# A change to a kernel

A Trainium2 kernel in raw Bass. Each change is traced through the code before it is run; then its result is given, and at the end why.

## The inputs

The reference program's inputs, by name, type and shape:

~~~text
x: float32 [625, 1024]
src: int32 [20625]
dst: int32 [20625]
edge_type_8: int32 [20625]
L0_gnn_weight: float32 [8, 1024, 1024]
L0_gnn_root: float32 [1024, 1024]
L0_gnn_bias: float32 [1024]
L0_gnn_w_gate: float32 [2048, 1024]
L0_gnn_b_gate: float32 [1024]
L0_ffn_weight_int8: int8 [1024, 1024]
L0_ffn_weight_scale: float32 [1024, 1]
L0_ffn_bias: float32 [1024]
L1_gnn_W: float32 [1024, 1024]
L1_gnn_b: float32 [1024]
L1_ffn_router_w: float32 [1024, 8]
L1_ffn_w1: float32 [8, 1024, 256]
L1_ffn_b1: float32 [8, 256]
L1_ffn_w2: float32 [8, 256, 1024]
L1_ffn_b2: float32 [8, 1024]
L1_ffn_sw1: float32 [1024, 256]
L1_ffn_sb1: float32 [256]
L1_ffn_sw2: float32 [256, 1024]
L1_ffn_sb2: float32 [1024]
~~~

## The kernel

This version passes the check below. Parts that the changes do not touch are left out, as marked.

~~~python
from contextlib import ExitStack
import numpy as np
import concourse.bass as bass
from concourse import mybir
F32 = mybir.dt.float32
F32R = mybir.dt.float32r
BF16 = mybir.dt.bfloat16
I32 = mybir.dt.int32
I8 = mybir.dt.int8
ALU = mybir.AluOpType
ACT = mybir.ActivationFunctionType
AX = mybir.AxisListType.X
N, D, R, E = 625, 1024, 8, 20625
P, C = 125, 5
NPAD = 626
HV = ((0, 314), (314, 312))
HX = D + 2
TH = HX // 3
RI = R * N
TILES = 164
TG = 4
HR = 112
NG = TILES // TG
# ... lines 24 to 27 left out
HC = CAP // 2
# ... lines 29 to 33 left out
RT = 10
SW = 2048
NHE = 8
NB = 8
WINDOWS = (0, 2, 4, 6)
SOLE = 10
ROWS = [[(slice(0, 128), c * P, 128)] for c in range(C - 1)] + [[(slice(0, 112), 500, 112), (slice(112, P), 612, 13)]]
HALF = (slice(0, 512), slice(512, D))
# ... lines 42 to 47 stand in the diff
    def up(self, *events):
        self.n += self.step
        for ev in events:
            self.value_of[ev] = (self.sem, self.n)
        return self.sem, self.step
class Waiter:
    def __init__(self, e):
        self.e, self.had = e, {}
    def wait_ge(self, sem, value):
        if self.had.get(id(sem), 0) < value:
            self.had[id(sem)] = value
            self.e.wait_ge(sem, value)
# ... lines 60 to 68 left out
class Banks:
    def __init__(self):
# ... lines 71 to 81 stand in the diff
        return b, old
    def drop(self, *names):
        for name in names:
            del self.held[name]
def gnn_ffn_kernel(nc, x, src, dst, typ, w_root, w_rel, w_gate, w_gnn, w_e1, w_e2, w_s1, w_s2, w_int8,
# ... lines 87 to 94 left out
    with ExitStack() as ctx:
        def sb(name, shape, dt, where=ctx):
            return where.enter_context(nc.sbuf_tensor(name, shape, dt))
        phx = ExitStack()
# ... lines 99 to 125 left out
        xTh = sb("xTh", [128, 8, NPAD], F32R)
        xTl = sb("xTl", [128, 8, NPAD], F32R)
# ... lines 128 to 140 stand in the diff
        identb = sb("identb", [128, 128], BF16)
# ... lines 142 to 155 left out
        rw = sb("rw", [128, 8, 8], F32)
# ... lines 157 to 162 stand in the diff
        Atot128 = sb("Atot", [128, C, N], F32, ph1)
        sb("hole1", [128, NHE * 514 - C * N], F32, ph1)
# ... lines 165 to 167 left out
        sb("hole2", [P, 9851 - NHE * 514 - C * N - 1024 - N], F32, ph1)
        Ar128 = sb("Ar", [128, 2, C, N], F32R, ph1)
# ... lines 170 to 175 stand in the diff
        kc = sb("kc", [128, TILES], F32, ph0)
        KR = sb("KR", [128, 4, TG * 128], F32, ph0)
        EQ = sb("EQ", [128, TG, TG * 128], BF16, ph0)
        later = sb("later", [128, (2 * TG - 1) * 128], BF16, ph0)
        cnt = sb("cnt", [128, TILES], F32, ph0)
        kd1 = sb("kd1", [128, TILES], F32, ph0)
# ... lines 182 to 187 stand in the diff
        uTl = sb("uTl", [128, 8, NPAD], F32R, ph3)
        sb("hole3", [P, 2 * C * D - 16 * NPAD], F32, ph3)
        X128 = sb("X", [128, C, D], F32, ph3)
        ph3.close()
        U, AT, BA, BB, Atot, Ar, X = (t[0:P] for t in (U128, AT128, BA128, BB128, Atot128, Ar128, X128))
# ... lines 193 to 215 left out
        def count(name, step=1):
            counts.append(Count(ctx.enter_context(nc.semaphore(name)), value_of, step))
            return counts[-1]
        def at(*event):
            return value_of[event] if known else value_of.get(event, (None, 0))
        product = count("products_done")
        a_hi, v_lo = count("act_high_parts"), count("dve_low_parts")
        a_row, v_row, p_row = count("act_done"), count("dve_done"), count("pool_done")
# ... lines 224 to 230 stand in the diff
        d_zero, d_slot = [count(f"adj_zeroed{i}", 16) for i in range(2)], count("slots_zeroed", 16)
# ... lines 232 to 235 left out
        d_he = [count(f"h_out{i}", 16) for i in range(NHE)]
# ... lines 237 to 242 left out
        d_sc = count("slots_filled", 16)
# ... lines 244 to 261 stand in the diff
        for hf in range(2):
# ... lines 263 to 269 left out
        for n in range(8):
# ... lines 271 to 273 left out
            if n == 6:
                group(w_e1[7], 128, *[("e1", 7, t) for t in range(4)])
# ... lines 276 to 295 stand in the diff
                e.copy(h, s).then_inc(*a_hi.up(*[("hi", t) for t in step(i)]))
                i = step(i)[-1] + 1
            split[0] = i
        def low_parts(e, on, to, split):
            i = split[0]
            while i < len(tiles) and step(i)[-1] < to:
                s, h, l = places(i)
                on.wait_ge(*at("hi", i))
                e.tensor_tensor(l, s, h.bitcast(F32), ALU.subtract).then_inc(*v_lo.up(*[("lo", t) for t in step(i)]))
                i = step(i)[-1] + 1
            split[0] = i
# ... lines 307 to 310 left out
        for a in range(0, NS * D // 128, 1534):
# ... lines 312 to 317 stand in the diff
        hs_stat = lambda k, c: (hsh[:, k, c * P:(c + 1) * P], hsl[:, k, c * P:(c + 1) * P])
# ... lines 319 to 328 left out
        own_tile = lambda j, hf: len(tiles) + 2 * j + hf
# ... lines 330 to 352 stand in the diff
            rows_in(U128, 0, d_x[0], ("x", 0))
# ... lines 354 to 359 left out
            on.wait_ge(*at("loaded", 0))
            rows_in(U128, 3, d_x[3], ("x", 3))
# ... lines 362 to 374 stand in the diff
                    on.wait_ge(*at("keys out"))
                    for kg in range(4):
                        e.dma_start(KR[:, kg, :], keyflat[kg * TG * 128:(kg + 1) * TG * 128].partition_broadcast(128)).then_inc(
# ... lines 378 to 428 left out
        def tensor(e, on):
            def turn(name, c, source, *ready):
                for q in range(2):
# ... lines 432 to 435 left out
                    for j in range(4):
                        k = 4 * q + j
# ... lines 438 to 453 stand in the diff
                        for ev in (*ready, *(old if k == 0 else ())):
                            on.wait_ge(*at(*ev))
                        ins = three(b, first + k, stat(k, c), k == 0, k == K - 1)
                        if k == K - 1:
                            ins.then_inc(*product.up((*name, c), *([("used", first + k)] if c == C - 1 else [])))
                        elif c == C - 1:
                            ins.then_inc(*product.up(("used", first + k)))
                banks.drop(*[(*name, c) for c in range(C)])
            def by_chunk(name, first, K, stat, freed, ready, between, middle):
                took = [banks.take((*name, c), freed(c)) for c in range(C)]
                for c, (b, old) in enumerate(took):
                    for k in range(K):
                        on.wait_ge(*at("lo", first + k))
                        for ev in (*ready(c), *(old if k == 0 else ())):
                            on.wait_ge(*at(*ev))
                        ins = three(b, first + k, stat(k, c), k == 0, k == K - 1)
                        if k == K - 1:
                            ins.then_inc(*product.up((*name, c), *([("used", first + k)] if c == C - 1 else [])))
                        elif c == C - 1:
                            ins.then_inc(*product.up(("used", first + k)))
                        if k == K // 2:
                            middle(c)
                    between(c)
            def end_chunks(name):
                banks.drop(*[(*name, c) for c in range(C)])
# ... lines 479 to 481 left out
            def keys_turned(c):
                if c == 1:
                    b, freed = banks.take(("keys",), ("key columns",))
                    for g in range(2):
                        on.wait_ge(*at("key rows"))
                        for ev in freed:
                            on.wait_ge(*at(*ev))
# ... lines 489 to 502 stand in the diff
# ... lines 503 to 529 left out
            took = [banks.take(("many", i)) for i in range(7)]
# ... lines 531 to 534 left out
            def gate_part(hf, k, c, b, old):
# ... lines 536 to 542 left out
                done = ([("gate", hf, c)] if k == 15 else []) + ([("used", i)] if c == C - 1 else [])
# ... lines 544 to 676 left out
                expert_in(n, (0,), tile["e1", n, 0], xeh[:, n % 2], xel[:, n % 2], (("xel", n, 1, 1),), lambda f, v: ("hm", n, f, v), True)
# ... lines 678 to 682 left out
                        i = tile["e2", n, hf, k]
# ... lines 684 to 827 left out
        def rest_products(e, on, freed):
# ... lines 829 to 839 left out
                    ins.then_inc(*g_pe.up(("g products", hf, k)))
# ... lines 841 to 847 stand in the diff
                e.activation(sm[:, 0, c:c + 1], mv[:, c, 1:2], ACT.Sqrt, bias=epst[:, 0:1]).then_inc(*a_row.up((name, "root", c)))
# ... lines 849 to 861 left out
            def pads(name, *ready):
                for t in (uTh, uTl):
                    for ev in ready:
                        on.wait_ge(*at(*ev))
                    e.activation(t[:, :, N:NPAD], onesf[:, 0:8].unsqueeze(2), ACT.Copy, scale=0.0).then_inc(*a_row.up((name,)))
            def key_rows(g):
                on.wait_ge(*at("equal", g - 4))
                e.dma_start(KR[:, g % 4, :], keyflat[g * TG * 128:(g + 1) * TG * 128].partition_broadcast(128)).then_inc(*d_kr[g % 4].up(("kr", g)))
            def adjacency_copy(r):
# ... lines 871 to 876 stand in the diff
                e.copy(ar_flat(r % 2), acb[r % 2]).then_inc(*a_row.up(("adj", r)))
            on.wait_ge(*at("eps"))
            e.activation(sm[:, 7, 0:1], epst[:], ACT.Sqrt).then_inc(*a_row.up(("table",)))
# ... lines 880 to 890 left out
            for c in range(2, C):
# ... lines 892 to 926 stand in the diff
                if q == 0 and 0 < r < R - 1:
                    adjacency_copy(r + 1)
            for ic in range(C):
                on.wait_ge(*at("adj turned", ic))
                e.copy(AT[:, ic, 0:4 * P], ps[0:P, banks.of["adj turn", ic, 0], 0:4 * P]).then_inc(*a_out.up(("at", ic, 0)))
# ... lines 932 to 957 left out
                on.wait_ge(*at("used", tile["gate", 1, 7]))
# ... lines 959 to 1021 left out
                    highs(tile["e1", n, t] + RT)
# ... lines 1023 to 1025 left out
                    highs(tile["e2", n, t // 2, t % 2] + RT)
# ... lines 1027 to 1072 left out
            for c in range(1, C):
                g = gathered[2 * c + 1]
                on.wait_ge(*at("back", 2 * c + 1))
                on.wait_ge(*at("comb"))
# ... lines 1077 to 1083 stand in the diff
                e.bn_stats(st[:, c, hf, :], source[:, c, HALF[hf]]).then_inc(*v_row.up((name, "stat", c, hf)))
            def begin(name, c):
                on.wait_ge(*at(name, "stat", c, 0))
                on.wait_ge(*at(name, "stat", c, 1))
# ... lines 1088 to 1118 left out
            def key_window(g):
                cols = slice(g * TG, (g + 1) * TG)
# ... lines 1121 to 1172 left out
            on.wait_ge(*at("n1", "f", C - 1))
            e.tensor_tensor(norm1[:, 0, :].unsqueeze(2), mv[:, :, 0:1], sm[:, 3, :].unsqueeze(2), ALU.mult).then_inc(*v_row.up(("first shift",)))
            e.tensor_scalar(norm1[:, 1, :], sm[:, 3, :], -1.0, None, ALU.mult).then_inc(*v_row.up())
            e.tensor_scalar(norm1[:, 2, :], sm[:, 3, :], 1.0, None, ALU.add).then_inc(*v_row.up())
# ... lines 1177 to 1200 stand in the diff
                if q == 0:
                    e.tensor_scalar(cn[:, r, c:c + 1], ps[0:P, b, 0:1], 1.0, None, ALU.max).then_inc(*v_out.up(("numbers", r, c)))
# ... lines 1203 to 1333 left out
                on.wait_ge(*at("used", tile["gate", 1, 7]))
# ... lines 1335 to 1418 left out
                    e.scalar_tensor_tensor(out=X[:, c, HALF[hf]], in0=ps[0:P, banks.of["sum", c, hf], :], scalar=deg[:, 3, c:c + 1], in1=X[:, c, HALF[hf]],
                                           op0=ALU.mult, op1=ALU.add).then_inc(*v_out.up(("x3", c, hf)))
# ... lines 1421 to 1493 left out
            e.tensor_reduce(sif[0:P], sv[:].rearrange("p k c n -> p (k c) n"), AX, ALU.add).then_inc(*v_row.up(("slot",)))
# ... lines 1495 to 1552 left out
                    lows(tile["e1", n, t] + RT)
# ... lines 1554 to 1556 left out
                    lows(tile["e2", n, t // 2, t % 2] + RT)
# ... lines 1558 to 1668 left out
        def pool(e, on):
# ... lines 1670 to 1701 left out
            for g in range(NG):
                to = adder(g)
# ... lines 1704 to 1714 left out
            def total(r):
                arf = ar_flat(r % 2).bitcast(F32)
                on.wait_ge(*at("adj", r))
                if r == 0:
                    on.wait_ge(*at("slot zero"))
                    for hf in range(2):
                        for c in range(C):
                            on.wait_ge(*at("h_out", R - 1, hf, c))
# ... lines 1723 to 1725 left out
                    e.tensor_tensor(flat, flat, arf, ALU.add).then_inc(*p_row.up(("total", r)))
# ... lines 1727 to 1732 stand in the diff
            for r in range(R):
# ... lines 1734 to 1757 left out
            e.iota(BA[:, 0:CAP], pattern=[[1, CAP]], base=NS7, channel_multiplier=0, **loose).then_inc(*p_row.up(("slot numbers",)))
            for c in range(C):
                for k in range(2):
# ... lines 1761 to 1766 stand in the diff
                    q, row = xe_row(n, j)
# ... lines 1768 to 1784 left out
        def many_pool(e, on):
            for ev in many_starts:
                on.wait_ge(*at(*ev))
            for r in range(R):
# ... lines 1789 to 1794 left out
                before = None
                for hf in range(2):
                    for way in (5, 6):
                        for k in range(C):
# ... lines 1799 to 1803 left out
                            before = ("f spread", r, hf, way, k)
# ... lines 1805 to 1856 left out
    def up(w):
        return w.reshape(-1, 8, 128, 256).transpose(0, 2, 1, 3).reshape(-1, 128, 2048)
# ... lines 1859 to 1887 left out
~~~

## The check

Each version is built for the chip and then run in the instruction-level simulator with its race detector on. The run must end, and the outputs must be finite and agree with the reference within bounds. A version can fail by a data race, a semaphore race, a deadlock, NaN or inf, wrong values, a read of memory that it has not written, or a refusal by the build. The simulator fills memory that was never written with NaN and refuses most reads of bytes that still belong to an earlier tile. The race detector takes semaphore waits and drains, with what follows from them, as order. Queue order serves between TensorE's matmuls and transposes, except in the row-tile case below; on another engine it does not order a compute instruction's write after an earlier compute instruction's read, whatever the distance. It also counts as data races, when nothing orders them, two engines on one PSUM bank and 32-partition quadrant, reads included; two matmuls from different row tiles of one tiling mode into one bank and quadrant; and two Pool instructions in which different Q7 cores both read or both write the same 16 partitions, the cores being counted from each operand's start partition. A wait on an engine's compute instruction covers its earlier compute instructions. Most reads of SBUF or PSUM bytes last written under another tensor's name are refused, padding included.

## Change 1, to the kernel above

~~~diff
--- before.py
+++ after.py
@@ -42,6 +42,12 @@
 LV = ((0, 250), (250, 124), (374, 252))
 LATE = [(R - 2, 0), (R - 1, 0), (R - 2, 1), (R - 2, 2), (R - 1, 1), (R - 1, 2)]
 ORDER = [(r, q) for r in range(R - 2) for q in range(3)] + LATE
+UNITS = [*range(1, R + 1), 0]
+FAST = (6, 7, 8)
+KINDS = ("b11", "t2", "t3", "t1", "t4", "b21", "b22")
+FL = 4 * len(KINDS)
+KEYS_IN_FAST = (3, 10, 17, 24)
+S_AT = 3
 class Count:
     def __init__(self, sem, value_of, step=1):
         self.sem, self.value_of, self.step, self.n = sem, value_of, step, 0
@@ -71,11 +77,14 @@
         self.clear()
     def clear(self):
         self.turn, self.held, self.freed, self.of = 0, {}, [()] * NB, {}
-    def take(self, name, *freed):
-        while self.turn % NB in self.held.values():
-            self.turn += 1
-        b = self.turn % NB
-        self.turn += 1
+    def take(self, name, *freed, where=None):
+        if where is None:
+            while self.turn % NB in self.held.values():
+                self.turn += 1
+            where = self.turn % NB
+        assert where not in self.held.values()
+        b = where
+        self.turn = where + 1
         self.held[name] = self.of[name] = b
         old = self.freed[b]
         self.freed[b] = freed or old
@@ -128,13 +137,20 @@
         norm1 = sb("norm1", [P, 4, C], F32)
         rc = sb("rc", [P, R, C], F32)
         sb("holex", [128, 2 * C * D - 16 * NPAD - (4 + R) * C], F32)
+        Sx = sb("Sx", [128, 10, 4, P], F32R, phx)
+        phx.close()
         U128 = sb("U", [128, C, D], F32)
         stage = sb("stage", [128, 2, SW], F32)
         rh = sb("rh", [128, RT, 512], F32R)
         rl = sb("rl", [128, RT, 512], F32R)
         EOs = sb("EOs", [HC, 3, D], F32, phx)
         phx.close()
+        stageC = sb("stageC", [128, SW], F32, phx)
+        V2 = sb("V2", [128, 2, 512], F32, phx)
+        phx.close()
         AT128 = sb("AT", [128, C, N], F32R)
+        stageE = sb("stageE", [128, SW], F32, phx)
+        phx.close()
         BA128 = sb("BA", [128, D], F32)
         BB128 = sb("BB", [128, D], F32)
         ident = sb("ident", [128, 128], F32)
@@ -157,6 +173,8 @@
         rwh = sb("rwh", [128, 8, 8], F32R)
         rwl = sb("rwl", [128, 8, 8], F32R)
         b1s = sb("b1s", [128, 9, 2], F32)
+        V3 = sb("V3", [128, 2, 512], F32, phx)
+        phx.close()
         W8a = sb("W8a", [128, 4, D // 4], I32)
         ps = ctx.enter_context(nc.psum_tensor("ps", [128, NB, 512], F32))
         ph1 = ExitStack()
@@ -170,6 +188,8 @@
         ph1.close()
         ph0 = ExitStack()
         He = sb("He", [128, NHE, 514], F32, ph0)
+        V5 = sb("V5", [128, 512], F32, phx)
+        phx.close()
         er = [sb(f"er{i}", [128, 2, 128], I32, ph0) for i in range(3)]
         kr0 = sb("kr0", [HR, 2, 128], F32, ph0)
         kr1 = sb("kr1", [HR, 2, 128], F32, ph0)
@@ -182,6 +202,8 @@
         idx = sb("idx", [128, TILES], I32, ph0)
         dum = sb("dum", [128, TG], F32, ph0)
         Z = sb("Z", [128, 1534], F32, ph0)
+        Sy = sb("Sy", [128, 6, 4, P], F32R, ph0)
+        stageD = sb("stageD", [128, SW], F32, ph0)
         ph0.close()
         ph3 = ExitStack()
         uTh = sb("uTh", [128, 8, NPAD], F32R, ph3)
@@ -224,7 +246,7 @@
         a_out, v_out = count("act_evicted"), count("dve_evicted")
         f_pe, f_dve = count("many_products"), count("many_dve")
         g_pe, g_dve = count("rest_products"), count("rest_dve")
-        d_group = [count(f"weights{i}", 16) for i in range(2)]
+        d_group = [count(f"weights{i}", 16) for i in range(5)]
         d_x = [count(f"x_in{c}", 16) for c in range(C)]
         d_edge, d_key = count("edges_in", 16), count("keys_out", 16)
         d_ba, d_bb = count("row_a_in", 16), count("row_b_in", 16)
@@ -244,18 +266,46 @@
         d_xe = [count(f"slots_in{i}", 16) for i in range(4)]
         d_eo = [count(f"expert_out{i}", 16) for i in range(3)]
         d_g = [count(f"expert_back{i}", 16) for i in range(2 * C)]
-        d_out = count("out_stored", 16)
+        d_out, d_pad = count("out_stored", 16), count("u_rows_in", 16)
         banks = Banks()
-        groups, tiles, tile = [], [], {}
-        def group(source, rows, *names, width=512):
+        groups, tiles, tile, vacant, latest = [], [], {}, [], {}
+        place = [stage[:, 0, :], stage[:, 1, :], stageC[:], stageD[:], stageE[:]]
+        stage_turn = [0]
+        def group(source, rows, *names, width=512, where=None):
+            if where is None:
+                where = stage_turn[0] % 2
+                stage_turn[0] += 1
+            g, mine = len(groups), []
             for t, name in enumerate(names):
                 tile[name] = len(tiles)
-                tiles.append((len(groups), t, rows, width))
-            groups.append((source, width, len(names)))
-        for q in range(4):
-            group(w_root[q], 128, *[("root", q // 2, q % 2 * 4 + t) for t in range(4)])
-        for q in range(4 * R):
-            group(w_rel[q], 128, *[("rel", q // 4, q % 4 // 2, q % 2 * 4 + t) for t in range(4)])
+                mine.append(len(tiles))
+                tiles.append((("loaded", g), where, t, rows, width))
+            groups.append((source, width, len(names), where, names[0] if names else None))
+            vacant.append([(part, i) for i in latest.get(where, []) for part in ("hi", "lo")])
+            latest[where] = mine
+            return g
+        def fast_group(u):
+            r, of = u - 1, {}
+            for kind, q, where in (("b11", 0, 0), ("b12", 2, 1), ("b22", 3, 2), ("b21", 1, 4)):
+                of[kind] = group(w_rel[4 * r + q], 128, where=where)
+                groups[of[kind]] = (w_rel[4 * r + q], 512, 4, where, ("fast", u, kind))
+            for kind in KINDS:
+                where = {"b11": 0, "t1": 0, "t3": 1, "b22": 2, "t2": 3, "t4": 3, "b21": 4}[kind]
+                latest[where] = []
+                for j in range(4):
+                    tile["fast", u, kind, j] = len(tiles)
+                    latest[where].append(len(tiles))
+                    came = ("loaded", of[kind]) if kind in of else ("made", u, kind, j // 2)
+                    tiles.append((came, where, j, 128, 512))
+            return of
+        fast_loads = {}
+        for u in UNITS:
+            if u in FAST:
+                fast_loads[u] = fast_group(u)
+            else:
+                for q in range(4):
+                    kind = ("root",) if u == 0 else ("rel", u - 1)
+                    group(w_root[q] if u == 0 else w_rel[4 * (u - 1) + q], 128, *[(*kind, q // 2, q % 2 * 4 + t) for t in range(4)])
         h_of = lambda r: hd[r].rearrange("p (c w) -> p c w", c=C)
         for r, q in ORDER:
             group(h_of(r)[:, :, q * TH:(q + 1) * TH], P, *[("h", r, q, k) for k in range(C)], width=TH)
@@ -276,20 +326,28 @@
         unit_tile = lambda unit, hf, k: tile[("root", hf, k) if unit == 0 else ("rel", unit - 1, hf, k)]
         Z0, G0, S1, H0 = tile["gate", 0, 0], tile["gnn", 0, 0], tile["s1", 0], tile["h", 0, 0, 0]
         in_h = range(H0, H0 + 3 * C * R)
-        slot = lambda i: (i + 1) % RT
+        slot = lambda i: (i - H0) % RT
+        F0 = {u: tile["fast", u, "b11", 0] for u in FAST}
+        out_order = []
+        for u in UNITS:
+            if u in FAST:
+                out_order += [(u, 1, 1), (u, 3, 1), (u, 1, 0), (u, 3, 0), (u, 0, 0), (u, 2, 0), (u, 4, 0), (u, 0, 1), (u, 2, 1), (u, 4, 1)]
+            elif u:
+                out_order += [(u, c, hf) for hf in range(2) for c in range(C)]
+        out_no = {name: s for s, name in enumerate(out_order)}
         def places(i):
-            g, t, rows, width = tiles[i]
+            _, where, t, rows, width = tiles[i]
             if i in in_h:
-                s, ring = stage[0:rows, g % 2, 0:C * TH].rearrange("p (k n) -> p k n", k=C), slice(slot(i), slot(i) + C)
+                s, ring = place[where][0:rows, 0:C * TH].rearrange("p (k n) -> p k n", k=C), slice(slot(i), slot(i) + C)
                 return s, rh[0:rows, ring, 0:TH], rl[0:rows, ring, 0:TH]
-            return stage[0:rows, g % 2, t * 512:(t + 1) * 512], rh[0:rows, slot(i), :], rl[0:rows, slot(i), :]
+            return place[where][0:rows, t * 512:(t + 1) * 512], rh[0:rows, slot(i), :], rl[0:rows, slot(i), :]
         def step(i):
             return range(i, i + C) if i in in_h else range(i, i + 1)
         def high_parts(e, on, to, split):
             i = split[0]
             while i < len(tiles) and step(i)[-1] < to:
                 s, h, _ = places(i)
-                on.wait_ge(*at("loaded", tiles[i][0]))
+                on.wait_ge(*at(*tiles[i][0]))
                 for t in step(i):
                     if t >= RT:
                         on.wait_ge(*at("used", t - RT))
@@ -312,6 +370,13 @@
             n = min(1534, NS * D // 128 - a)
             zeros.append((xev[:, a:a + n], Z[:, 0:n]))
         zeros.append((eod[NS7:NS7 + 128, :], Z[:, 0:D]))
+        def s_piece(n, p):
+            high = Sx[:, 2 * n + p, :, :]
+            low = Sx[:, 8 + p, :, :] if n == 0 else Sy[:, 2 * (n - 1) + p, :, :]
+            return high, low
+        s_raw = [V3[:, 0, 0:4 * P], V3[:, 1, 0:4 * P], V2[:, 0, 0:4 * P], V2[:, 1, 0:4 * P]]
+        s_raw = [t.rearrange("p (k n) -> p k n", k=4) for t in s_raw]
+        s_stat = lambda n, p, j: tuple(t[:, j, :] for t in s_piece(n, p))
         x_stat = lambda k, c: (xTh[:, k, c * P:(c + 1) * P], xTl[:, k, c * P:(c + 1) * P])
         u_stat = lambda k, c: (uTh[:, k, c * P:(c + 1) * P], uTl[:, k, c * P:(c + 1) * P])
         z_stat = lambda k, c: x_stat(k, c) if k < 8 else u_stat(k - 8, c)
@@ -330,23 +395,22 @@
         h_out = [("h_out", R - 1, hf, c) for hf in range(2) for c in range(C)]
         def sync(e, on):
             def load(g):
-                source, width, n = groups[g]
-                name = next(k for k, i in tile.items() if tiles[i][0] == g)
-                if g >= 2:
-                    for i in range(len(tiles)):
-                        if tiles[i][0] == g - 2:
-                            on.wait_ge(*at("hi", i))
-                            on.wait_ge(*at("lo", i))
+                source, width, n, where, name = groups[g]
+                for ev in vacant[g]:
+                    on.wait_ge(*at(*ev))
+                if name[0] == "fast" and name[2] == "b12" and name[1] != FAST[0]:
+                    for h in range(2):
+                        on.wait_ge(*at("made", name[1] - 1, "t3", h))
                 if name[0] == "h":
                     for c in range(C):
                         on.wait_ge(*at("h_out", name[1], min(name[2], 1), c))
-                if g in (tiles[tile["e1", 2, 0]][0], tiles[tile["e2", 0, 0, 0]][0]):
+                if name in (("e1", 2, 0), ("e2", 0, 0, 0)):
                     on.wait_ge(*at("slots_in", 0, 1))
-                to = stage[:, g % 2, 0:n * width]
+                to = place[where][:, 0:n * width]
                 if name[0] == "h":
                     to = to.rearrange("p (k n) -> p k n", k=n)
-                e.dma_start(to, source).then_inc(*d_group[g % 2].up(("loaded", g)))
-            first = lambda *name: tiles[tile[name]][0]
+                e.dma_start(to, source).then_inc(*d_group[where].up(("loaded", g)))
+            first = lambda *name: tiles[tile[name]][0][1]
             def rows_in(to, c, sem, *events):
                 for place, row, n in ROWS[c]:
                     e.dma_start(to[place, c, :], x[row:row + n, :]).then_inc(*sem.up(*events))
@@ -362,13 +426,21 @@
             on.wait_ge(*at("loaded", 1))
             on.wait_ge(*at("last rows zero"))
             rows_in(U128, 4, d_x[4], ("x", 4))
-            on.wait_ge(*at("x", 3))
-            e.dma_start(BA128[:], rbias.partition_broadcast(128)).then_inc(*d_ba.up(("rbias",)))
             def adjacency_in(r):
                 on.wait_ge(*at("adj", r - 2))
                 e.dma_start(acr[r % 2], adjacency(r, 0)).then_inc(*d_adj[r % 2].up(("acb first", r)))
             for g in range(2, first("h", 0, 0, 0)):
                 load(g)
+                if g == first("root", 0, 4):
+                    for j in range(4):
+                        for part in ("hi", "lo"):
+                            on.wait_ge(*at(part, tile["fast", FAST[-1], "b21", j]))
+                    for h in range(2):
+                        on.wait_ge(*at("made", FAST[-1], "t4", h))
+                    e.dma_start(BA128[:], rbias.partition_broadcast(128)).then_inc(*d_ba.up(("rbias",)))
+                if g == first("root", 1, 4):
+                    on.wait_ge(*at("fast", FAST[-1], "b22", ("E", 2)))
+                    e.dma_start(U128[P:128, :, :], x[0:3 * C, :].rearrange("(p c) d -> p c d", c=C)).then_inc(*d_pad.up(("u rows",)))
                 if g == 3:
                     on.wait_ge(*at("key rows"))
                     e.dma_start(keyd.rearrange("(g p) q -> p g q", g=2), kr1[:]).then_inc(*d_key.up(("keys out",)))
@@ -438,16 +510,16 @@
                         ins = e.transpose(ps[:, b, j * P:(j + 1) * P], source[:, c, k * 128:(k + 1) * 128], ident[0:P, 0:P])
                     ins.then_inc(*product.up((name, "turned", c, q)))
                     banks.drop((name, "turn", c, q))
-            def three(b, i, stats, first, last):
-                rows, width = tiles[i][2:]
+            def three(b, i, stats, first, last, again=False):
+                rows, width = tiles[i][3:]
                 mh, ml = rh[0:rows, slot(i), 0:width], rl[0:rows, slot(i), 0:width]
                 sh, sl = stats
                 parts = [(sh, mh), (sh, ml)] + ([(sl, mh)] if sl is not None else [])
                 for n, (a, m) in enumerate(parts):
-                    ins = e.matmul(ps[0:P, b, 0:width], a, m, start=first and n == 0, stop=last and n == len(parts) - 1)
+                    ins = e.matmul(ps[0:P, b, 0:width], a, m, start=first and n == 0, stop=last and n == len(parts) - 1, skip_group_check=again)
                 return ins
-            def by_tile(name, first, K, stat, freed, ready=()):
-                took = [banks.take((*name, c), freed(c)) for c in range(C)]
+            def by_tile(name, first, K, stat, freed, ready=(), where=None):
+                took = [banks.take((*name, c), freed(c), where=where[c] if where else None) for c in range(C)]
                 for k in range(K):
                     for c, (b, old) in enumerate(took):
                         on.wait_ge(*at("lo", first + k))
@@ -489,14 +561,76 @@
                         rows = (HR, TILES - HR)[g]
                         e.transpose(ps[:, b, g * HR:g * HR + rows], kr1[0:rows, g, :], ident[0:rows, 0:rows]).then_inc(*product.up(("keys turned",)))
                     banks.drop(("keys",))
-            for unit in range(R + 1):
+            def fast_unit(u, of):
+                t0 = F0[u]
+                last = lambda kind: tile["fast", u, kind, 3]
+                def part(kind, j, role, stat, start, stop, *ready):
+                    i = tile["fast", u, kind, j]
+                    b, old = held[role]
+                    on.wait_ge(*at("lo", i))
+                    for ev in (*ready, *(old if start else ())):
+                        on.wait_ge(*at(*ev))
+                    return three(b, i, stat, start, stop, kind in ("t4", "b21", "b22"))
+                def ends(ins, kind, j, role, last_role):
+                    done = ([("fast", u, kind, role)] if j == 3 else []) + ([("used", tile["fast", u, kind, j])] if role == last_role else [])
+                    if done:
+                        ins.then_inc(*product.up(*done))
+                held = {}
+                for p in range(2):
+                    held["W", p] = banks.take(("fast", u, "W", p), ("he", u, 2 * p, 0), where=of.get(("W", p)))
+                held["E", 1] = banks.take(("fast", u, "E", 1), ("he", u, 4, 0), where=of.get(("E", 1)))
+                for p in range(2):
+                    held["X", p] = banks.take(("fast", u, "X", p), ("v2", u, p), where=of.get(("X", p)))
+                for p in range(2):
+                    held["Y", p] = banks.take(("fast", u, "Y", p), ("he", u, 2 * p + 1, 0), where=of.get(("Y", p)))
+                for j in range(4):
+                    for p in range(2):
+                        ends(part("b11", j, ("W", p), x_stat(j, 2 * p), j == 0, j == 3), "b11", j, ("W", p), ("E", 1))
+                    ends(part("b11", j, ("E", 1), x_stat(j, 4), j == 0, j == 3), "b11", j, ("E", 1), ("E", 1))
+                for j in range(4):
+                    for p in range(2):
+                        ends(part("t2", j, ("X", p), s_stat(1, p, j), j == 0, j == 3, ("s lo", 1, p)), "t2", j, ("X", p), ("X", 1))
+                banks.drop(("fast", u, "X", 0), ("fast", u, "X", 1))
+                for j in range(4):
+                    for p in range(2):
+                        ends(part("t3", j, ("Y", p), s_stat(2, p, j), j == 0, j == 3, ("s lo", 2, p)), "t3", j, ("Y", p), ("Y", 1))
+                held["Z", 0] = banks.take(("fast", u, "Z", 0), ("he", u, 0, 1), where=of.get(("Z", 0)))
+                held["Z", 1] = banks.take(("fast", u, "Z", 1), ("he", u, 2, 1), where=held["X", 0][0])
+                held["E", 2] = banks.take(("fast", u, "E", 2), ("he", u, 4, 1), where=held["X", 1][0])
+                for j in range(4):
+                    for p in range(2):
+                        ends(part("t1", j, ("Z", p), s_stat(0, p, j), j == 0, j == 3, ("s lo", 0, p)), "t1", j, ("Z", p), ("E", 2))
+                    ends(part("t1", j, ("E", 2), x_stat(j, 4), j == 0, j == 3), "t1", j, ("E", 2), ("E", 2))
+                for j in range(4):
+                    for p in range(2):
+                        ends(part("t4", j, ("Y", p), x_stat(4 + j, 2 * p + 1), False, j == 3, ("v3", u, p)), "t4", j, ("Y", p), ("Y", 1))
+                for j in range(4):
+                    for p in range(2):
+                        ends(part("b21", j, ("W", p), x_stat(4 + j, 2 * p), False, j == 3, ("v1", u, p)), "b21", j, ("W", p), ("E", 1))
+                    ends(part("b21", j, ("E", 1), x_stat(4 + j, 4), False, j == 3, ("v5", u)), "b21", j, ("E", 1), ("E", 1))
+                for j in range(4):
+                    for p in range(2):
+                        ends(part("b22", j, ("Z", p), s_stat(3, p, j), False, j == 3, ("s lo", 3, p), ("he", u, 2 * p + 1, 1)), "b22", j, ("Z", p), ("E", 2))
+                    ends(part("b22", j, ("E", 2), x_stat(4 + j, 4), False, j == 3), "b22", j, ("E", 2), ("E", 2))
+                banks.drop(*[("fast", u, *role) for role in held if role[0] != "X"])
+                return {role: b for role, (b, _) in held.items()}
+            had = {}
+            for n, unit in enumerate(UNITS):
+                if unit in FAST:
+                    of = {} if not had else {("W", 0): had["Y", 0], ("W", 1): had["Y", 1], ("E", 1): had["W", 0], ("X", 0): had["W", 1], ("X", 1): had["E", 1],
+                                             ("Y", 0): had["Z", 0], ("Y", 1): had["Z", 1], ("Z", 0): had["E", 2]}
+                    had = fast_unit(unit, of)
+                    continue
                 for hf in range(2):
-                    freed = lambda c, unit=unit, hf=hf: ("u" if unit == 0 else "he", unit, c, hf) if unit else ("u", 0, c, hf)
+                    freed = lambda c, unit=unit, hf=hf: ("he", unit, c, hf) if unit else ("u", 0, c, hf)
                     first = unit_tile(unit, hf, 0)
-                    if unit == 0 and hf == 0:
-                        by_chunk(("unit", 0, 0), first, 8, x_stat, freed, lambda c: (("n1", "lo", c, 1),), keys_turned,
+                    if n == 0 and hf == 0:
+                        by_chunk(("unit", unit, 0), first, 8, x_stat, freed, lambda c: (("n1", "lo", c, 1),), keys_turned,
                                  lambda c: turn("n1", c + 1, U, ("n1", "norm", c + 1)) if 1 <= c < C - 1 else None)
-                        end_chunks(("unit", 0, 0))
+                        end_chunks(("unit", unit, 0))
+                    elif had:
+                        roles = [("Y", 0), ("Y", 1), ("W", 0), ("W", 1), ("E", 1)] if hf == 0 else [("Z", 0), ("Z", 1), ("E", 2), ("Y", 0), ("Y", 1)]
+                        by_tile(("unit", unit, hf), first, 8, x_stat, freed, where=[had[role] for role in roles])
                     else:
                         by_tile(("unit", unit, hf), first, 8, x_stat, freed)
             u_turn = lambda c: turn("un", c, U, *[("u", R, c, q) for q in range(3)])
@@ -841,7 +975,60 @@
             on.wait_ge(*at("g x", 1))
         def scalar(e, on):
             split = [0]
-            highs = lambda to: high_parts(e, on, to, split)
+            def h_store(u, c, hf):
+                n = out_no[u, c, hf]
+                on.wait_ge(*at("he", u, c, hf))
+                if hf == 0:
+                    to, rows = h_of(u - 1)[:, c, 0:514], He[:, n % NHE, :]
+                else:
+                    to, rows = h_of(u - 1)[:, c, 514:HX], He[:, n % NHE, 2:514]
+                e.dma_start(to, rows).then_inc(*d_he[n % NHE].up(("he slot", n), ("h_out", u - 1, hf, c)))
+            def h_copy(u, c, hf, b, *ready):
+                n = out_no[u, c, hf]
+                on.wait_ge(*at(*ready))
+                if n >= NHE:
+                    on.wait_ge(*at("he slot", n - NHE))
+                on.wait_ge(*at("he edge"))
+                e.copy(He[0:P, n % NHE, 2:514], ps[0:P, b, :]).then_inc(*a_out.up(("he", u, c, hf)))
+            def fast_between(i):
+                for u in FAST:
+                    if i - F0[u] == 13:
+                        for p in range(2):
+                            on.wait_ge(*at("fast", u, "b11", ("W", p)))
+                            on.wait_ge(*at("s lo", 3, 1))
+                            if u != FAST[0]:
+                                on.wait_ge(*at("he", u - 1, 2 * p, 1))
+                            e.copy(V2[0:P, p, :], ps[0:P, banks.of["fast", u, "W", p], :]).then_inc(*a_out.up(("v1", u, p)))
+                        on.wait_ge(*at("fast", u, "b11", ("E", 1)))
+                        on.wait_ge(*at("key sum"))
+                        if u != FAST[0]:
+                            on.wait_ge(*at("he", u - 1, 4, 1))
+                        e.copy(V5[0:P, :], ps[0:P, banks.of["fast", u, "E", 1], :]).then_inc(*a_out.up(("v5", u)))
+                    if i - F0[u] == 27:
+                        for p in range(2):
+                            h_store(u, 2 * p + 1, 1)
+                    if i - F0[u] == 31:
+                        for p in range(2):
+                            h_store(u, 2 * p + 1, 0)
+                    if i - F0[u] == 33:
+                        for p in range(2):
+                            h_copy(u, 2 * p, 0, banks.of["fast", u, "W", p], "fast", u, "b21", ("W", p))
+                        h_copy(u, 4, 0, banks.of["fast", u, "E", 1], "fast", u, "b21", ("E", 1))
+                        for c in (0, 2, 4):
+                            h_store(u, c, 0)
+                    if i - F0[u] == 39:
+                        for c in (0, 2, 4):
+                            h_store(u, c, 1)
+            def highs(to):
+                while split[0] < to and split[0] < len(tiles):
+                    i = split[0]
+                    fast_between(i)
+                    high_parts(e, on, step(i)[-1] + 1 if step(i)[-1] < to else i, split)
+                    if split[0] == i:
+                        break
+            def s_high(n, p):
+                on.wait_ge(*at("s raw", n, p))
+                e.copy(s_piece(n, p)[0], s_raw[n]).then_inc(*a_row.up(("s hi", n, p)))
             def root(name, c):
                 on.wait_ge(*at(name, "mv", c))
                 on.wait_ge(*at("eps"))
@@ -871,6 +1058,7 @@
                 on.wait_ge(*at("acb", r))
                 if r == 0:
                     on.wait_ge(*at("slot zero"))
+                    on.wait_ge(*at("fast", FAST[-1], "b22", ("E", 2)))
                 if r >= 2:
                     on.wait_ge(*at("spread", r - 2, 2, C - 1))
                     on.wait_ge(*at("total", r - 2))
@@ -892,35 +1080,35 @@
                 root("n1", c)
                 turned("n1", c, xTh)
             highs(10)
-            g, s = 0, 0
-            for unit in range(R + 1):
+            g = 0
+            def next_key_rows(g):
+                if g < NG - 1:
+                    if g == 0:
+                        key_rows(4)
+                    if g + 5 < NG:
+                        key_rows(g + 5)
+                return g + 1
+            for n, unit in enumerate(UNITS):
+                if unit in FAST:
+                    for l in range(FL):
+                        highs(F0[unit] + l + RT)
+                        if l in KEYS_IN_FAST:
+                            g = next_key_rows(g)
+                    continue
                 for hf in range(2):
-                    if unit or hf:
+                    if n or hf:
                         for k in range(8):
                             highs(unit_tile(unit, hf, k) + RT)
-                            if k % 8 in WINDOWS and g < NG - 1:
-                                if g == 0:
-                                    key_rows(4)
-                                if g + 5 < NG:
-                                    key_rows(g + 5)
-                                g += 1
-                    if unit == R and hf == 1:
+                            if k % 8 in WINDOWS:
+                                g = next_key_rows(g)
+                            if n == S_AT and k % 2:
+                                s_high((4 * hf + k // 2) % 4, hf)
+                    if unit == 0 and hf == 1:
                         adjacency_copy(0)
-                    for c in range(C):
-                        if unit:
-                            on.wait_ge(*at("unit", unit, hf, c))
-                            if s >= NHE:
-                                on.wait_ge(*at("he slot", s - NHE))
-                            on.wait_ge(*at("he edge"))
-                            e.copy(He[0:P, s % NHE, 2:514], ps[0:P, banks.of["unit", unit, hf, c], :]).then_inc(*a_out.up(("he", unit, c, hf)))
-                        if unit:
-                            on.wait_ge(*at("he", unit, c, hf))
-                            if hf == 0:
-                                to, rows = h_of(unit - 1)[:, c, 0:514], He[:, s % NHE, :]
-                            else:
-                                to, rows = h_of(unit - 1)[:, c, 514:HX], He[:, s % NHE, 2:514]
-                            e.dma_start(to, rows).then_inc(*d_he[s % NHE].up(("he slot", s), ("h_out", unit - 1, hf, c)))
-                            s += 1
+                    if unit:
+                        for c in range(C):
+                            h_copy(unit, c, hf, banks.of["unit", unit, hf, c], "unit", unit, hf, c)
+                            h_store(unit, c, hf)
             adjacency_copy(1)
             for r, q in ORDER[:-2]:
                 highs(tile["h", r, q, 0] + RT)
@@ -1077,7 +1265,102 @@
                 e.activation(g[0:P], g[0:P], ACT.Copy, scale=gs[:, 6, c:c + 1]).then_inc(*a_row.up(("back scaled", c)))
         def vector(e, on):
             split = [0]
-            lows = lambda to: low_parts(e, on, to, split)
+            def summed(u, kind, h, a, b, to, *ready):
+                for ev in ready:
+                    on.wait_ge(*at(*ev))
+                cols = slice(1024 * h, 1024 * h + 1024)
+                e.tensor_tensor(place[to][:, cols], place[a][:, cols], place[b][:, cols], ALU.add).then_inc(*v_row.up(("made", u, kind, h)))
+            def split_off(u, kind, h):
+                return [(part, tile["fast", u, kind, 2 * h + j]) for part in ("hi", "lo") for j in range(2)]
+            def h_made(u, c, hf, b, v, op, *ready):
+                n = out_no[u, c, hf]
+                for ev in ready:
+                    on.wait_ge(*at(*ev))
+                if n >= NHE:
+                    on.wait_ge(*at("he slot", n - NHE))
+                on.wait_ge(*at("he edge"))
+                e.tensor_tensor(He[0:P, n % NHE, 2:514], ps[0:P, b, :], v, op).then_inc(*v_out.up(("he", u, c, hf)))
+            def fast_before(i):
+                for u in FAST:
+                    if i - F0[u] == 17:
+                        for p in range(2):
+                            on.wait_ge(*at("fast", u, "t2", ("X", p)))
+                            on.wait_ge(*at("v1", u, p))
+                            e.tensor_tensor(V2[0:P, p, :], ps[0:P, banks.of["fast", u, "X", p], :], V2[0:P, p, :], ALU.add).then_inc(*v_out.up(("v2", u, p)))
+                    if i - F0[u] == 21:
+                        for p in range(2):
+                            on.wait_ge(*at("fast", u, "t3", ("Y", p)))
+                            on.wait_ge(*at("v2", u, p))
+                            on.wait_ge(*at("s lo", 1, 1))
+                            if u != FAST[0]:
+                                on.wait_ge(*at("he", u - 1, 2 * p + 1, 1))
+                            e.tensor_tensor(V3[0:P, p, :], ps[0:P, banks.of["fast", u, "Y", p], :], V2[0:P, p, :], ALU.add).then_inc(*v_out.up(("v3", u, p)))
+                    if i - F0[u] == 25:
+                        for p in range(2):
+                            h_made(u, 2 * p + 1, 1, banks.of["fast", u, "Z", p], V3[0:P, p, :], ALU.subtract, ("fast", u, "t1", ("Z", p)), ("v3", u, p))
+                    if i - F0[u] == 29:
+                        for p in range(2):
+                            h_made(u, 2 * p + 1, 0, banks.of["fast", u, "Y", p], V2[0:P, p, :], ALU.add, ("fast", u, "t4", ("Y", p)), ("v2", u, p))
+                    if i - F0[u] == 37:
+                        for p in range(2):
+                            h_made(u, 2 * p, 1, banks.of["fast", u, "Z", p], V2[0:P, p, :], ALU.subtract, ("fast", u, "b22", ("Z", p)), ("v2", u, p))
+                        h_made(u, 4, 1, banks.of["fast", u, "E", 2], V5[0:P, :], ALU.subtract, ("fast", u, "b22", ("E", 2)), ("v5", u))
+            def fast_after(i):
+                for u in FAST:
+                    of = fast_loads[u]
+                    if i - F0[u] == 1:
+                        summed(u, "t1", 0, 0, 1, 0, ("loaded", of["b12"]), *split_off(u, "b11", 0))
+                    if i - F0[u] == 3:
+                        summed(u, "t1", 1, 0, 1, 0, ("loaded", of["b12"]), *split_off(u, "b11", 1))
+                        for h in range(2):
+                            summed(u, "t2", h, 0, 2, 3, ("loaded", of["b22"]), ("made", u, "t1", h), *(split_off(u - 1, "t4", h) if u != FAST[0] else ()))
+                    if i - F0[u] == 5:
+                        summed(u, "t3", 0, 1, 2, 1, ("made", u, "t1", 0))
+                        summed(u, "t4", 0, 3, 4, 3, ("loaded", of["b21"]), *split_off(u, "t2", 0))
+                    if i - F0[u] == 7:
+                        summed(u, "t3", 1, 1, 2, 1, ("made", u, "t1", 1))
+                        summed(u, "t4", 1, 3, 4, 3, ("loaded", of["b21"]), *split_off(u, "t2", 1))
+            def lows(to):
+                while split[0] < to and split[0] < len(tiles):
+                    i = split[0]
+                    if step(i)[-1] >= to:
+                        break
+                    fast_before(i)
+                    low_parts(e, on, step(i)[-1] + 1, split)
+                    fast_after(i)
+            def half_of(c, kh):
+                return [t[:, 4 * kh:4 * kh + 4, c * P:(c + 1) * P].bitcast(F32) for t in (xTh, xTl)]
+            def s_low(n, p):
+                on.wait_ge(*at("s hi", n, p))
+                h, l = s_piece(n, p)
+                e.tensor_tensor(l, s_raw[n], h.bitcast(F32), ALU.subtract).then_inc(*v_row.up(("s lo", n, p)))
+            def s_op(out, a, b, op, after, *ready):
+                for ev in ready:
+                    on.wait_ge(*at(*ev))
+                e.tensor_tensor(out, a, b, op).then_inc(*v_row.up(after))
+            def s_made(n, p):
+                t0, t1, t2, t3 = s_raw
+                (h11, l11), (h12, l12), (h21, l21), (h22, l22) = half_of(2 * p, 0), half_of(2 * p, 1), half_of(2 * p + 1, 0), half_of(2 * p + 1, 1)
+                if n == 0:
+                    if p:
+                        s_low(3, p - 1)
+                    before = (("s lo", 0, p - 1), ("s lo", 1, p - 1), ("s lo", 3, p - 1)) if p else (("n1", "lo", C - 1, 1), ("n1", "turned", C - 1, 1))
+                    s_op(t0, h21, h22, ALU.subtract, ("s one", 0, p), *before)
+                    s_op(t1, l21, l22, ALU.subtract, ("s two", 0, p))
+                    s_op(t0, t0, t1, ALU.add, ("s raw", 0, p), ("s one", 0, p), ("s two", 0, p))
+                if n == 1:
+                    s_op(t1, t0, h11, ALU.subtract, ("s one", 1, p), ("s raw", 0, p))
+                    s_op(t1, t1, l11, ALU.subtract, ("s raw", 1, p), ("s one", 1, p))
+                    s_low(0, p)
+                if n == 2:
+                    s_op(t2, h11, h21, ALU.subtract, ("s one", 2, p), *([("s lo", 2, p - 1)] if p else []))
+                    s_op(t3, l11, l21, ALU.subtract, ("s two", 2, p))
+                    s_op(t2, t2, t3, ALU.add, ("s raw", 2, p), ("s one", 2, p), ("s two", 2, p))
+                    s_low(1, p)
+                if n == 3:
+                    s_op(t3, t1, h12, ALU.add, ("s one", 3, p), ("s raw", 2, p))
+                    s_op(t3, t3, l12, ALU.add, ("s raw", 3, p), ("s one", 3, p))
+                    s_low(2, p)
             def stats(name, c, hf, source, *ready):
                 for ev in ready:
                     on.wait_ge(*at(*ev))
@@ -1177,24 +1460,35 @@
             on.wait_ge(*at("first shift"))
             e.tensor_scalar(norm1[:, 3, :], norm1[:, 0, :], -1.0, None, ALU.mult).then_inc(*v_row.up(("first kept",)))
             g = 0
-            for unit in range(R + 1):
+            for n, unit in enumerate(UNITS):
+                if unit in FAST:
+                    for l in range(FL):
+                        lows(F0[unit] + l + RT)
+                        if l in KEYS_IN_FAST and g < NG:
+                            key_window(g)
+                            g += 1
+                    continue
                 for hf in range(2):
-                    if unit or hf:
+                    if n or hf:
                         for k in range(8):
                             lows(unit_tile(unit, hf, k) + RT)
                             if k % 8 in WINDOWS and g < NG:
                                 key_window(g)
                                 g += 1
-                    for c in range(C):
-                        b = banks.of["unit", unit, hf, c]
-                        if unit == 0 and hf == 0 and c == C - 1:
-                            key_window(g)
-                            g += 1
-                        if unit == 0:
+                            if n == S_AT and k % 2:
+                                s_made((4 * hf + k // 2) % 4, hf)
+                        if n == S_AT and hf:
+                            s_low(3, 1)
+                    elif n == 0:
+                        key_window(g)
+                        g += 1
+                    if unit == 0:
+                        for c in range(C):
                             on.wait_ge(*at("unit", 0, hf, c))
                             on.wait_ge(*at("rbias"))
                             on.wait_ge(*at("n1", "turned", C - 1, 1))
-                            e.tensor_tensor(U[:, c, HALF[hf]], ps[0:P, b, :], BA[:, HALF[hf]], ALU.add).then_inc(*v_out.up(("u", 0, c, hf)))
+                            e.tensor_tensor(U[:, c, HALF[hf]], ps[0:P, banks.of["unit", 0, hf, c], :], BA[:, HALF[hf]], ALU.add).then_inc(*v_out.up(("u", 0, c, hf)))
+            assert g == NG
             def spread(r, q, c):
                 b, (cols, to) = banks.of["spread", r, q, c], PARTS[q]
                 on.wait_ge(*at("spread", r, q, c))
@@ -1727,6 +2021,10 @@
             for r in range(2):
                 on.wait_ge(*at("added", NG - 2))
                 on.wait_ge(*at("added", NG - 1))
+                for c in (0, 2, 4):
+                    on.wait_ge(*at("he", FAST[-1], c, 1))
+                for j in range(4):
+                    on.wait_ge(*at("lo", tile["fast", FAST[-1], "b22", j]))
                 e.dma_start(acr[r], adjacency(r, 0)).then_inc(*d_adj_first[r].up(("acb first", r)))
             for r in range(2):
                 second_adder(r)
@@ -1761,6 +2059,7 @@
                     on.wait_ge(*at("SI"))
                     on.wait_ge(*at("n4", "norm", c))
                     on.wait_ge(*at("slot zero"))
+                    on.wait_ge(*at("u rows"))
                     e.indirect_dma_start(xed, bass.IndirectOffsetOnAxis(ap=SI[:, k, c:c + 1], axis=0), U128[:, c, :], None).then_inc(*d_sc.up(("filled",)))
             def slots_in(n):
                 for j in range(2):
~~~

### Trace

1. Hunks in order.
- Constants: `UNITS` = [1..8, 0], `FAST` = 6, 7, 8, `FL` = 28.
- `Banks.take` gains `where`; matmul chains reuse chosen banks.
- New overlays through `phx`: `Sx` over `U128`, `stageC`/`V2` over `AT128`, `stageE` over `BA128` and what follows, `V3` over `W8a`, `V5` after `He`; `Sy` and `stageD` end `ph0`.
- `d_group` grows to 5 semaphores, `d_pad` is new; `group` records `vacant`; `fast_group` adds 28 tiles per fast unit; `slot` = `(i - H0) % RT`.
- Sync: `load` waits on `vacant`; the `rbias` load moves late; a DMA rewrites `U128[P:128]`.
- Tensor: `fast_unit`, `skip_group_check`.
- Scalar: `h_store`, `h_copy`, `fast_between`, `s_high`. Vector: `summed`, `h_made`, `s_made`.
- Pool: waits before the `acr` loads and the scatter.

2. Indices. Units 1..5 hold tiles 0..79, `F0` = 80, 108, 136, root 164..179, `H0` = 180. `slot(180)` = 0, so five-tile steps fit the ring of 10. Key windows: unit 1 gives 1+4, units 2..5 give 32, fast units 12; 49 ≥ `NG` = 41, so `g == NG` holds, the last window falling at l = 24 of unit 6.

3. Overlay sizes, per partition. `Sx`: 10·4·125·4 = 20000 B within `U128`'s 20480. `stageC`+`V2`: 8192+4096 = 12288 within `AT128`'s 12500. `stageE`: 8192 = `BA128`+`BB128`. `V3`: 4096 = `W8a`. All fit if an overlay begins where the next tensor does.

4. `V5` is different. It is allocated after `He` while `ph0` is open, then released by `phx.close()`. So its 2048 B lie under the tensors that follow: `er0` (2·128·4 = 1024 B) and `er1` (1024 B). `kr0` starts beyond. The first write of `V5` is at i = 93 on ScalarE, behind `on.wait_ge(*at("key sum"))`. The readers of `er` and the producer of "key sum" are left out.

5. `Sy` and `stageD` in `ph0`. Offsets in floats: `He` 4112, `er` 768, `kr0`/`kr1` 512, `kc` 164, `KR` 2048, `EQ` 1024, `later` 448, `cnt` 164, `kd1` 164, `idx` 164, `dum` 4, `Z` 1534: 11106 printed, plus anything unprinted. `Sy` adds 3000 (to 14106), `stageD` 2048 (to 16154). In `ph1`, `Ar128` spans 9851..16101. So both lie over `Ar128`. `adjacency_copy(0)` waits on ("fast", 8, "b22", ("E", 2)), the last matmul of unit 8. It covers all TensorE reads of `Sy`, and "lo" of the t4 tiles, hence the VectorE and ScalarE reads of `stageD`. The write of slot 1 follows on ScalarE behind the same wait. Their first writes go over bytes no printed line used earlier.

6. `Sx` over `U`. `s_high(0,0)` waits "s raw", which follows ("n1","lo",4,1) and ("n1","turned",4,1): TensorE's reads of `U` are done. `U` is rewritten at unit 0 after ("unit",0,hf,c), later on TensorE than every `Sx` read. Rows 125..127 are rewritten by the new DMA after the last fast matmul, and the scatter waits "u rows". That DMA's DRAM side is 15 rows as (3, 5, D), matching `U128[125:128]`.

7. `s_made` scratch. n=0: t0, t1 written after the `before` waits; for p=1 these are "s lo" 0, 1, 3 of p=0, covering the readers of t0 and t1 (ScalarE's through "s hi"; the t1 read in n=3 through the later "s lo" 3). n=1 overwrites t1 after "s raw" 0, its reader. n=3 overwrites t3 after "s raw" 2. n=2, p=1 writes t3 with no wait of its own, but "s lo" (3,0) was waited in n=0. Cycle? `s_low(0,p)` comes after `lows(+RT)` of k=3; `s_high(0)` comes after `highs` of k=1; ScalarE needs only earlier VectorE work. No cycle.

8. Algebra, Winograd form. S1 = A21−A22, S2 = S1−A11, S3 = A11−A21, S4 = S2+A12; T1 = B11+B12, T2 = T1+B22, T3 = B12+B22, T4 = T2+B21. V2 = A11B11 + S2T2 = (A21−A22)T2 − A11(B12+B22). C21 = S3T3 + A22T4 + V2 = A21(T2−T3) + A22B21 = A21B11 + A22B21, correct. C22 = S1T1 − (S3T3+V2) = −(A21−A22)B22 − (A11−A21)T3 + A11T3 = A21B12 + A22B22, correct. C12 = S1T1 + S4B22 − V2 = S1T1 + A12B22 − S2T1 − A11B11 = A11B12 + A12B22, correct. Chunk 4: A1·T1 + A2·B22 − A1·B11, correct. Loads: q=0 b11, q=2 b12, q=1 b21, q=3 b22 agree with `q // 2` = column half.

9. Stage places in unit 6. `summed` t1 overwrites place 0 after hi/lo of b11. t3 h=0 overwrites place 1 after "made t1 0". It reads place 2 after "loaded b22", waited at offset 3. t3 h=1 waits "made t1 1". t4 overwrites place 3 after `split_off(t2)`. The t2 sum of the next unit waits `split_off(u-1,"t4")`. Next unit's loads: place 0 waits hi/lo of t1 tiles; those highs follow the t2 highs, which waited "made t2", and a later ScalarE count covers it. Place 2 waits the b22 tiles, later than "made t3"; place 4 likewise beyond "made t4". Does unit 7's b11 load come in time? It needs tiles up to 99, its high is 108. First load to place 4 has an empty `vacant`; `rbias` now arrives only after unit 8's b21 split and t4 sums. Early users of `BB128` or `AT128` are left out.

10. Ring against evictions. VectorE before lo(i), with TensorE free up to tile i−1 only. Offset 17 needs t2 (≤7), 21 needs t3 (≤11), 25 needs t1 (≤15), 29 needs t4 (≤19, after "v3" at 21), 37 needs b22 (≤27, after "he" at 25). ScalarE at 13 needs b11, at 33 needs b21. Next unit's W banks are old Y, freed at 29, needed at tile 28: lo(28) precedes, VectorE reaches 29 after lo(28), fine. X of the next unit takes old W1/E1, freed at 33, needed at tile 32. Y takes old Z, freed at 37, needed at tile 36. Does ScalarE at 33 wait on anything later? b21 needs "v1", "v5", done. For unit 8, offset 39 = tile 175 < 180 is reached. Root hf=0 takes Y0, Y1, W0, W1, E1 at tile 164 (offset 28); TensorE stops at W0 until ScalarE's offset 33, whose preceding high 168 needs used(158), done.

11. He slots. `out_no` for unit 6 starts at 50: (6,1,1)=50, (6,3,1)=51 wait slots 42, 43, stored in unit 5. 58, 59 at offset 37 wait 50, 51, stored at 27. 57 waits 49. Unit 7's 60 (tile 133) waits 52, stored at 111. 64..66 wait 56..58, 58 stored at 119. Each store on a slot follows a copy that waited the previous store, so `d_he` counts are unambiguous.

12. `V2` reuse. ScalarE's "v1" write waits ("he",u−1,2p,1), later on `v_out` than the reads at 29. `V3` write waits ("he",u−1,2p+1,1) and "s lo"(1,1). `V2`'s first write waits "s lo"(3,1). Continued accumulation: each chain owns a whole bank, `start` only first, and the reader ("v1","v3","v5","he") is waited before TensorE resumes. The Trainium skill's page "PSUM — Partial Sum Buffer" allows a synchronised read mid-group. Each `tensor_tensor` has at most one PSUM input.

13. Pool. `acr` loads wait the last `V5` reads; `acr`'s place, and `V3` against the `W8a` load, are left out.

14. Weighing. No printed line yields a fault; algebra, ring, banks and slots close. The riskiest new access is the `V5` write over `er0`/`er1`, closed as printed by `on.wait_ge(*at("key sum"))`. Rounding from the extra sums and unseen overlaps remain. The forecast is a pass.

Verdict before the run: it passes the check (chance of passing: 62 in 100).

### Result

The version passed the check.

## Why change 1 passed

A near version read memory that it had not written, or went out of bounds:

~~~text
RuntimeError: Attempt to read data for sbuf tensor U (id: 46) accessed memory that's potentially conflicting with
  - Sx (line 106, 
~~~

From that version to this one:

~~~diff
--- before.py
+++ after.py
@@ -267,5 +267,5 @@
         d_eo = [count(f"expert_out{i}", 16) for i in range(3)]
         d_g = [count(f"expert_back{i}", 16) for i in range(2 * C)]
-        d_out = count("out_stored", 16)
+        d_out, d_pad = count("out_stored", 16), count("u_rows_in", 16)
         banks = Banks()
         groups, tiles, tile, vacant, latest = [], [], {}, [], {}
@@ -439,4 +439,7 @@
                         on.wait_ge(*at("made", FAST[-1], "t4", h))
                     e.dma_start(BA128[:], rbias.partition_broadcast(128)).then_inc(*d_ba.up(("rbias",)))
+                if g == first("root", 1, 4):
+                    on.wait_ge(*at("fast", FAST[-1], "b22", ("E", 2)))
+                    e.dma_start(U128[P:128, :, :], x[0:3 * C, :].rearrange("(p c) d -> p c d", c=C)).then_inc(*d_pad.up(("u rows",)))
                 if g == 3:
                     on.wait_ge(*at("key rows"))
@@ -2057,4 +2060,5 @@
                     on.wait_ge(*at("n4", "norm", c))
                     on.wait_ge(*at("slot zero"))
+                    on.wait_ge(*at("u rows"))
                     e.indirect_dma_start(xed, bass.IndirectOffsetOnAxis(ap=SI[:, k, c:c + 1], axis=0), U128[:, c, :], None).then_inc(*d_sc.up(("filled",)))
             def slots_in(n):
~~~

The weak place is `Sx`, laid over `U128`. `Sx` has 128 partitions and covers 10·4·125·4 = 20000 B of the 20480 B per partition. `s_high` and `s_low` write `s_piece(n, p)` on all 128 partitions. Later, unit 0 rewrites `U[:, c, HALF[hf]]`, but `U` is `U128[0:P]`, so only partitions 0 to 124 return to the name `U`. The scatter reads `U128[:, c, :]`, partitions 125 to 127 included. The check's rule decides: most reads of bytes last written under another tensor's name are refused, padding included.

The near version lacked the DMA into `U128[P:128, :, :]`, and its message names `U` in conflict with `Sx`. The message does not name the instruction; the scatter is the likely reader. In the earlier kernel no `Sx` existed, and `rows_in` had written those rows as `U` for chunks 0 to 3. For chunk 4 `ROWS` stops at partition 124, and the writer of its last rows is not printed.

Two waits place the DMA. `at("fast", FAST[-1], "b22", ("E", 2))` is the last fast matmul, so every TensorE read of `Sx` is done, and those reads had waited on "s lo", which follows "s hi". `on.wait_ge(*at("u rows"))` holds the scatter until the DMA's full increment has arrived, which the Trainium skill's page "DMA: Bandwidth & Descriptors" gives as the sign that all data landed. Whether those rows would affect an output on a chip is not run.

The trace in hindsight. Step 6 decided it: it noted the rewrite of rows 125 to 127 and the "u rows" wait. Step 14 nevertheless ranked `V5` as the riskiest access; the near run points at `Sx` over `U`.

Step 9 is false in "It needs tiles up to 99": unit 7's b11 load waits on unit 6's t1 tiles, offsets 12 to 15 from tile 80, so on tiles up to 95. The load still comes in time for high 108.

Steps 4, 5, 9 and 13 rested on left-out lines: "key sum", the unprinted lines 165 to 167 that fix where `Ar128` starts, early users of `BB128` and `AT128`, and `acr` and `W8a`. The pass settles these, and the rounding, for the simulator only.

To carry over. When a new SBUF tensor is overlaid on an existing one, compare the partitions the overlay writes with those later rewritten under the old name and with those of every later read. Padding partitions outside a `[0:P]` view count too.
